# A change to a kernel

A Trainium2 kernel in raw Bass. Each change is traced through the code before it is run; then its result is given, and at the end why.

## The inputs

From the reference program:

~~~python
kernel_name = 'mk_conv_seq_d1_conv_nhwc128_r2_d59a15'
~~~

The reference program's inputs, by name, type and shape:

~~~text
x: float32 [32, 32, 32, 64]
L0_conv_ln1_g: float32 [64]
L0_conv_ln1_b: float32 [64]
L0_conv_qkv_w: float32 [64, 192]
L0_conv_qkv_b: float32 [192]
L0_conv_proj_w: float32 [64, 64]
L0_conv_proj_b: float32 [64]
L0_conv_rpb: float32 [225, 4]
L0_conv_ln2_g: float32 [64]
L0_conv_ln2_b: float32 [64]
L0_conv_fc1_w: float32 [64, 256]
L0_conv_fc1_b: float32 [256]
L0_conv_fc2_w: float32 [256, 64]
L0_conv_fc2_b: float32 [64]
~~~

## The kernel

This version passes the check below. Parts that the changes do not touch are left out, as marked.

~~~python
from contextlib import ExitStack
import numpy as np
import concourse.bass as bass
from concourse import mybir
F32, F32R, I32 = mybir.dt.float32, mybir.dt.float32r, mybir.dt.int32
ACT = mybir.ActivationFunctionType
ALU = mybir.AluOpType
AXX = mybir.AxisListType.X
P = 128
BATCH, SIDE, C = 32, 32, 64
WIN, SHIFT, HEADS = 8, 4, 4
HD = C // HEADS
N = WIN * WIN
FF = 4 * C
GI = P // SIDE
GROUPS = BATCH // GI
ROW = SIDE * C
PIECE = WIN * C
PIECES = ROW // PIECE
STEPS = 2 * GI
PAIRS = STEPS * GROUPS
BANK = 512
IMG = 4 * P
S = GROUPS * PIECES
# ... lines 25 to 31 stand in the diff
    at = np.stack(np.meshgrid(np.arange(WIN), np.arange(WIN), indexing="ij")).reshape(2, -1)
    rel = (at[:, :, None] - at[:, None, :]).transpose(1, 2, 0) + (WIN - 1)
    index = rel[..., 0] * (2 * WIN - 1) + rel[..., 1]
    return index[BY_COLUMN][:, BY_COLUMN]
def shift_masks():
    region = np.zeros((SIDE, SIDE), np.int32)
    parts = (slice(0, -WIN), slice(-WIN, -SHIFT), slice(-SHIFT, None))
    for a, hs in enumerate(parts):
        for b, ws in enumerate(parts):
            region[hs, ws] = 3 * a + b
    k = SIDE // WIN
    win = region.reshape(k, WIN, k, WIN).transpose(0, 2, 1, 3).reshape(k, k, N)[:, :, BY_COLUMN]
    out = np.zeros((2, N, 2, 2, N), np.float32)
    for v, wi in enumerate((0, k - 1)):
        for wj in range(k):
# ... lines 47 to 90 stand in the diff
            return ctx.enter_context(nc.sbuf_tensor(name, [P, *shape], dtype))
        def sem(name):
            return ctx.enter_context(nc.semaphore(name))
        def psum(name, banks):
            return ctx.enter_context(nc.psum_tensor(name, [P, banks * BANK], F32))
# ... lines 96 to 102 stand in the diff
        xT = [sb(f"xT{i}", GI * IMG) for i in range(2)]
        qT = [sb(f"qT{i}", IMG) for i in range(2)]
        kT = [sb(f"kT{i}", IMG) for i in range(2)]
        kX = [sb(f"kX{i}", 2, IMG) for i in range(2)]
        vX = [sb(f"vX{i}", 32, VW) for i in range(2)]
        probs = [sb(f"probs{i}", 2 * BANK) for i in range(4)]
        probsT = [sb(f"probsT{i}", 2 * BANK) for i in range(2)]
        o_rows = [sb(f"o_rows{i}", 2 * P) for i in range(2)]
        oT = [sb(f"oT{i}", GI * IMG) for i in range(2)]
        negmax = [sb(f"negmax{i}", 16) for i in range(2)]
        inverse = [sb(f"inverse{i}", 16) for i in range(2)]
        squares = [sb(f"squares{i}", PIECE) for i in range(2)]
        stat_sum = sb("stat_sum", SIDE)
        stat_mean = sb("stat_mean", SIDE)
        stat_sq = sb("stat_sq", SIDE)
        stat_var = sb("stat_var", SIDE)
        stat_rstd = sb("stat_rstd", SIDE)
        minus_half = sb("minus_half", SIDE)
        one_over_c = sb("one_over_c", SIDE)
        eps = sb("eps", SIDE)
        ident = sb("ident", P)
        v_bias = sb("v_bias", P)
        y_bias = sb("y_bias", C)
        y_upper = sb("y_upper", C)
        pick = sb("pick", P)
        pick_r = sb("pick_r", P, dtype=F32R)
        y_rows = sb("y_rows", BANK, dtype=F32R)
        bias = sb("bias", 3, BANK)
        params = sb("params", sum(width for _, width in PARAM_COLUMNS))
        def param(name):
            at = 0
            for other, width in PARAM_COLUMNS:
                if other == name:
                    return params[:, at:at + width]
                at += width
# ... lines 138 to 144 stand in the diff
        w1 = sb("w1", FF)
        bqkv = sb("bqkv", 2)
        bf1 = sb("bf1", 2)
        xT2 = [sb(f"xT2_{i}", BANK) for i in range(2)]
        y2T = [sb(f"y2T{i}", BANK) for i in range(2)]
        hidden = [[probs[2 * i + half] for half in range(2)] for i in range(2)]
        xT2_bank = [scores[:, 0:BANK], scores[:, BANK:2 * BANK]]
        fc1_bank = [trans, outs2]
        fc2_bank, y2_bank = work
        x_loaded, params_in = [sem(f"x_loaded{i}") for i in range(2)], sem("params_in")
        pool_ready, zeroed, vX_zeroed = sem("pool_ready"), sem("zeroed"), sem("vX_zeroed")
        params_ready, bias_made = sem("params_ready"), sem("bias_made")
        y_bias_summed, y_bias_made = sem("y_bias_summed"), sem("y_bias_made")
        upper_made, rows_made = sem("upper_made"), sem("rows_made")
        w1_ready, biases_summed = sem("w1_ready"), sem("biases_summed")
        scores_ready, scores_taken = sem("scores_ready"), sem("scores_taken")
        negmax_ready, shifted, probs_ready = sem("negmax_ready"), sem("shifted"), sem("probs_ready")
# ... lines 162 to 169 stand in the diff
        ln_rstd, xn_ready = sem("ln_rstd"), sem("xn_ready")
        xT2_ready, xT2_copied = sem("xT2_ready"), sem("xT2_copied")
        fc1_ready, gelu_done = sem("fc1_ready"), sem("gelu_done")
        fc2_ready, y2T_copied = sem("fc2_ready"), sem("y2T_copied")
        y2_ready, out_ready, stored = sem("y2_ready"), sem("out_ready"), sem("stored")
        xn_v = xn[:, :].rearrange("q (p c w f) -> q p c w f", p=2, c=WIN, w=2)
        def first_half(G, i):
            before = (i - 1) % PIECES
            return (xn_v[:, before // 2, SHIFT:WIN, before % 2, :],
                    x[:, G * ROW + i * PIECE:][:, 0:SHIFT * C], i * WIN, SHIFT)
# ... lines 180 to 182 left out
        def halves(G, i):
            found = [first_half(G, i)] if i else []
# ... lines 185 to 195 left out
        def rows_of(hbm, g, c0=0, c1=SIDE):
            for a in range(GI):
                for r0, r1, s0 in ((0, SIDE - SHIFT, SHIFT), (SIDE - SHIFT, SIDE, 0)):
                    rows = hbm[g * GI + a:g * GI + a + 1, s0:s0 + r1 - r0, c0:c1]
                    yield (x[SIDE * a + r0:SIDE * a + r1, g * ROW + c0 * C:g * ROW + c1 * C],
                           rows.rearrange("o r c f -> (o r) (c f)"))
        @block.sync
        def _(sp):
            def load(g):
                if g >= 2:
                    sp.wait_ge(x_loaded[g % 2], 16 * COPIES * (g // 2))
                for dst, src in rows_of(x_d, g):
# ... lines 208 to 215 stand in the diff
                                     kT[par][C * (1 - w) + odd:C * (2 - w):2, :])\
                          .then_inc(kX_loaded[par], 16)
            load(0)
            sp.dma_start(params[:, :], params_d).then_inc(params_in, 16)
            load(1)
            sp.wait_ge(zeroed, 2)
# ... lines 222 to 228 stand in the diff
                if n >= 0 and s == 2 and g + 3 < GROUPS:
                    load(g + 3)
            stores = 0
            for g in range(GROUPS):
                last = g == GROUPS - 1
                for i in range(PIECES):
                    if i < PIECES - 1 and not last:
                        continue
                    sp.wait_ge(out_ready, PIECES * g + i + 1)
                    c0, c1 = (WIN * i, WIN * (i + 1)) if last else (0, SIDE)
                    for src, dst in rows_of(out_d, g, c0, c1):
                        sp.dma_start(dst, src).then_inc(stored, 16)
                        stores += 1
            sp.wait_ge(stored, 16 * stores)
        @block.gpsimd
        def _(pool):
# ... lines 245 to 247 left out
            nc.gpsimd.memset(ident[:, :], 0.0).then_inc(pool_ready, 1)
            pool.wait_ge(pool_ready, 1)
            nc.gpsimd.affine_select(out=ident[:, :], in_=ident[:, :], compare_op=ALU.not_equal,
                                    fill=1.0, base=0, pattern=[[-1, P]], channel_multiplier=1)\
# ... lines 252 to 254 left out
            def mean(sums, means, cols):
# ... lines 256 to 259 left out
            def rstd(u, j):
# ... lines 261 to 267 left out
            def centre(dst, src, c0, n):
                m = stat_mean[:, c0:c0 + n].unsqueeze(2).to_broadcast([P, n, C])
                return nc.gpsimd.tensor_tensor(dst, src.rearrange("q (a f) -> q a f", f=C), m, ALU.add)
            def scale(u, j):
# ... lines 272 to 274 left out
                nc.gpsimd.tensor_tensor(chunk, chunk, r, ALU.mult).then_inc(xn_ready, 1)
            def centre2(s):
                r = s % PIECES
                mean(S + s + 1, MEANS + s + 1, slice(r * WIN, (r + 1) * WIN))
                if s >= PIECES:
                    pool.wait_ge(xT2_ready, s - 3)
                centre(xn[:, r * PIECE:(r + 1) * PIECE].rearrange("q (a f) -> q a f", f=C),
                       x[:, s * PIECE:(s + 1) * PIECE], r * WIN, WIN).then_inc(ln_centred, 1)
            mean(PIECES, 1, slice(0, SIDE))
            centre(*first_half(0, 0))
            centre(*second_half(0, 0)).then_inc(ln_centred, 1)
            centre(*first_half(0, 1)).then_inc(ln_centred, 1)
            for j in range(PIECES):
                rstd(j, j)
            def shift_pair(n):
                pool.wait_ge(negmax_ready, n + 1)
                top = negmax[n % 2][:, :].unsqueeze(2).to_broadcast([P, 16, N])
                e = probs[n % 4][:, :].rearrange("q (a m) -> q a m", m=N)
                nc.gpsimd.tensor_tensor(e, e, top, ALU.add).then_inc(shifted, 1)
            def norm(n):
                for group, i in ln_at("scale", n):
                    scale(PIECES * group + i, i)
                for group, i in ln_at("mean", n):
                    if group < GROUPS:
                        a, b = ((0, 2), None, (2, 3), (3, 4))[i]
                        mean(PIECES * group + b, means_before(group, i), slice(a * WIN, b * WIN))
# ... lines 301 to 314 stand in the diff
                for group, j in ln_at("rstd", n):
                    rstd(PIECES * group + j, j)
            for n in range(PAIRS):
                shift_pair(n)
                norm(n)
            for s in range(S - 2):
                if s + 4 < S:
                    centre2(s + 4)
                if s + 3 >= PIECES and s + 3 < S:
                    rstd(S + s + 3, (s + 3) % PIECES)
        @block.vector
        def _(dve):
# ... lines 327 to 330 left out
            def square_sum(u, r):
                dve.wait_ge(ln_squares, u + 1)
                nc.vector.tensor_reduce(stat_sq[:, r * WIN:(r + 1) * WIN],
                                        squares[r % 2][:, :].rearrange("q (a f) -> q a f", f=C),
                                        AXX, ALU.add).then_inc(ln_sq, 1)
            def scale_rows(u, j):
# ... lines 337 to 339 left out
                nc.vector.tensor_tensor(chunk, chunk, r, ALU.mult).then_inc(xn_ready, 1)
# ... lines 341 to 349 left out
            done = nc.vector.memset(pick[32:33, :], 1.0)
            done.then_inc(zeroed, 1)
# ... lines 352 to 355 left out
            for half, i in ((second_half, 1), (first_half, 2), (second_half, 2), (first_half, 3),
                            (second_half, 3)):
                dst, src, c0, n = half(0, i)
                done = nc.vector.tensor_tensor(
                    dst, src.rearrange("q (a f) -> q a f", f=C),
                    stat_mean[:, c0:c0 + n].unsqueeze(2).to_broadcast([P, n, C]), ALU.add)
                if half == second_half and i > 1:
                    done.then_inc(ln_centred, 1)
# ... lines 364 to 370 left out
            dve.wait_ge(y_bias_summed, 1)
            nc.vector.tensor_tensor(y_bias[:, :], outs[:, 0:C], bproj[:, :], ALU.add)\
              .then_inc(y_bias_made, 1)
            for j in range(PIECES):
# ... lines 375 to 381 left out
                for at in ((0, 1), (2,))[j]:
                    nc.vector.tensor_tensor(
                        bias[:, at, :].rearrange("q (h p m) -> q h p m", h=HEADS, p=2), r, m,
                        ALU.add).then_inc(bias_made, 1)
            def make_rows():
# ... lines 387 to 399 left out
                nc.vector.tensor_scalar(w1[:, :], w1raw[:, :], gain[:, 1:2], None, ALU.mult)\
                  .then_inc(w1_ready, 1)
            dve.wait_ge(bias_made, 3)
            def bias_and_max(n):
                k = n % 2
                e = probs[n % 4]
                dve.wait_ge(scores_ready, n + 1)
                nc.vector.tensor_tensor(
                    e[:, :].rearrange("q (u a m) -> q a u m", u=2, a=2),
                    scores[:, :].rearrange("q (a u m) -> q a u m", a=2, u=2),
                    bias[:, k:k + 2, :].rearrange("q u (a m) -> q a u m", a=2), ALU.add)\
                  .then_inc(scores_taken, 1)
                dve.wait_ge(scores_taken, n + 1)
                nc.vector.tensor_reduce(negmax[n % 2][:, :], e[:, :].rearrange("q (a m) -> q a m", m=N),
                                        AXX, ALU.max, negate=True).then_inc(negmax_ready, 1)
            def divide(n):
                o = outs[:, 0:16 * (HD + 1)].rearrange("q (t d) -> q t d", d=HD + 1)
                dve.wait_ge(outs_ready, n + 1)
                nc.vector.reciprocal(inverse[n % 2][:, :], o[:, :, HD]).then_inc(inverse_ready, 1)
                dve.wait_ge(inverse_ready, n + 1)
                nc.vector.tensor_tensor(o_rows[n % 2][:, :].rearrange("q (t d) -> q t d", d=HD),
                                        o[:, :, 0:HD],
                                        inverse[n % 2][:, :].unsqueeze(2).to_broadcast([P, 16, HD]),
                                        ALU.mult).then_inc(outs_taken, 1)
            def norm(n):
                for group, i in ln_at("square_sum", n):
                    square_sum(PIECES * group + i, i)
                for group, i in ln_at("sum", n):
                    if group == GROUPS:
                        sum2(i)
                        continue
                    if i == 0:
                        dve.wait_ge(x_loaded[group % 2], 16 * COPIES * (group // 2 + 1))
                        dve.wait_ge(ln_mean, means_before(group - 1, 3))
                    row_sum(x[:, group * ROW + i * PIECE:][:, 0:PIECE], i)
# ... lines 435 to 468 stand in the diff
                    dst = x[:, (s - 3) * PIECE:(s - 2) * PIECE]
                    nc.vector.tensor_tensor(dst, y2_bank[:, :], dst, ALU.add).then_inc(out_ready, 1)
                if s + 4 < S:
                    sum2(s + 4)
                if PIECES <= s + 2 < S:
                    scale_rows(S + s + 2, (s + 2) % PIECES)
                if PIECES <= s + 3 < S:
                    square_sum(S + s + 3, (s + 3) % PIECES)
        @block.scalar
        def _(act):
            def square(u, j, centred):
                act.wait_ge(ln_centred, centred)
                if u >= 2:
                    act.wait_ge(ln_sq, u - 1)
# ... lines 483 to 510 stand in the diff
            nc.scalar.activation(bqkv[:, 1:2], scores[:, 1:2], ACT.Copy).then_inc(params_ready, 1)
            nc.scalar.activation(v_bias[:, :], scores[:, 2:3].to_broadcast([P, P]), ACT.Copy)\
              .then_inc(params_ready, 1)
            nc.scalar.activation(bqkv[:, 0:1], scores[:, 0:1], ACT.Copy, scale=float(HD) ** -0.5)\
              .then_inc(params_ready, 1)
            nc.scalar.activation(bf1[:, :], scores[:, 3:5], ACT.Copy).then_inc(params_ready, 1)
# ... lines 517 to 523 left out
            def copy_trans(n):
                act.wait_ge(trans_ready, n + 1)
                nc.scalar.activation(probsT[n % 2][:, :], trans[:, :], ACT.Copy)\
                  .then_inc(trans_copied, 1)
            def copy_oT(n):
                act.wait_ge(oT_ready, n + 1)
                g, s = divmod(n, STEPS)
                dst = oT[g % 2][:, :].rearrange("q (a i r) -> q i a r", i=2 * STEPS, r=WIN)
                nc.scalar.activation(
                    dst[:, 2 * s:2 * s + 2],
                    outsT[:, 0:2 * P].rearrange("q (i a r) -> q i a r", i=2, r=WIN), ACT.Copy)\
                  .then_inc(oT_copied, 1)
            for n in range(PAIRS + TAIL):
                if n < PAIRS:
                    exp(n)
                for group, j in ln_at("square", n):
                    u = PIECES * group + j
# ... lines 541 to 553 stand in the diff
                  .then_inc(xT2_copied, 1)
            def gelu(s):
                for half in range(2):
                    act.wait_ge(fc1_ready, 2 * s + half + 1)
                    nc.scalar.activation(hidden[s % 2][half][:, :], fc1_bank[half][:, :],
                                         ACT.Gelu_apprx_tanh, bias=bf1[:, half:half + 1])\
# ... lines 560 to 565 left out
            for s in range(S + 1):
# ... lines 567 to 570 left out
                if PIECES <= s + 3 < S:
                    square(S + s + 3, (s + 3) % PIECES, S + s + 4)
                if s:
                    copy_y2T(s - 1)
        @block.tensor
        def _(pe):
# ... lines 577 to 626 stand in the diff
                mm(scores[:, t:t + 1], wraw[:, t, :], shift[:, 0:1], stop=False)
                mm(scores[:, t:t + 1], ident[:, :], bqkv_raw[:, t:t + 1], start=False)
            for t in range(2):
                mm(scores[:, 3 + t:4 + t], w1raw[0:C, t * P:(t + 1) * P], shift[0:C, 1:2], stop=False)
                done = mm(scores[:, 3 + t:4 + t], ident[:, :], bf1_raw[:, t:t + 1], start=False)
            done.then_inc(biases_summed, 1)
            def warm(n):
# ... lines 634 to 653 stand in the diff
                    for p in range(2):
                        at = (2 * k + u) * P + p * N
                        for w in range(2):
                            for hh in range(2):
                                rows = slice(32 * (2 * w + hh), 32 * (2 * w + hh + 1))
                                out = scores[w * N:(w + 1) * N, hh * BANK + u * 256:][:, 0:256]\
                                    .rearrange("q (h p m) -> q p h m", h=2, p=2)[:, p]
                                done = mm(out, qT[two][rows, at:at + N], kX[two][rows, :, at:at + N])
                done.then_inc(scores_ready, 1)
            def transpose_probs(n):
                pe.wait_ge(probs_ready, n + 1)
                if n:
                    pe.wait_ge(trans_copied, n)
                for t in range(8):
                    done = nc.tensor.transpose(trans[:, t * P:(t + 1) * P],
                                               probs[n % 4][:, t * P:(t + 1) * P], ident[:, :])
                done.then_inc(trans_ready, 1)
            def weigh(n):
                image, k = divmod(n, 2)
                if k == 0:
                    copied("V", image // GI, image % GI)
                pe.wait_ge(trans_copied, n + 1)
                if n:
                    pe.wait_ge(outs_taken, n)
                else:
                    pe.wait_ge(y_bias_made, 1)
                for u in range(2):
# ... lines 681 to 690 stand in the diff
                if n:
                    pe.wait_ge(oT_copied, n)
                for u in range(2):
                    done = nc.tensor.transpose(outsT[:, u * P:(u + 1) * P],
                                               o_rows[n % 2][:, u * P:(u + 1) * P], ident[:, :])
                done.then_inc(oT_ready, 1)
            def transpose_piece(s):
                pe.wait_ge(xn_ready, S + s + 1)
                if s >= 2:
                    pe.wait_ge(xT2_copied, s - 1)
                else:
                    pe.wait_ge(scores_taken, PAIRS)
                for k in range(4):
                    at = s % PIECES * PIECE + k * P
                    done = nc.tensor.transpose(xT2_bank[s % 2][:, k * P:(k + 1) * P],
                                               xn[:, at:at + P], ident[:, :])
                done.then_inc(xT2_ready, 1)
            score(0)
            for n in range(PAIRS + TAIL):
# ... lines 710 to 737 stand in the diff
                    if s:
                        pe.wait_ge(gelu_done, 2 * s - 1 + half)
                    for w in range(2):
                        rows = slice(C * w, C * (w + 1))
                        done = mm(fc1_bank[half][:, w * BANK:(w + 1) * BANK],
                                  w1[rows, half * P:(half + 1) * P], xT2[s % 2][rows, :])
                    done.then_inc(fc1_ready, 1)
            def fc2(s):
                if s:
                    pe.wait_ge(y2T_copied, s)
                for half in range(2):
                    pe.wait_ge(gelu_done, 2 * s + half + 1)
                    for w in range(2):
                        done = mm(fc2_bank[C * w:C * (w + 1), :], w2[:, half, :],
                                  hidden[s % 2][half][:, w * BANK:(w + 1) * BANK], start=half == 0,
                                  stop=half == 1)
                done.then_inc(fc2_ready, 1)
            def transpose_y2(s):
# ... lines 756 to 758 left out
                for k in range(4):
                    done = nc.tensor.transpose(y2_bank[:, k * P:(k + 1) * P],
                                               y2T[s % 2][:, k * P:(k + 1) * P], ident[:, :])
                done.then_inc(y2_ready, 1)
# ... lines 763 to 770 left out
                    transpose_y2(s - 2)
def pack_params(ln1_g, ln1_b, qkv_w, qkv_b, proj_w, proj_b, rpb, ln2_g, ln2_b, fc1_w, fc1_b, fc2_w,
                fc2_b):
    def twice(a):
        return np.concatenate([a, a])
    turns = np.arange(C).reshape(2, 2, HD).transpose(0, 2, 1).reshape(-1)
# ... lines 777 to 794 stand in the diff
    import concourse.bacc as bacc
    from concourse.bass_utils import run_bass_kernel_spmd
    x = np.ascontiguousarray(inputs["x"])
    params = pack_params(**{name.removeprefix("L0_conv_"): np.asarray(a)
                            for name, a in inputs.items() if name != "x"})
    nc = bacc.Bacc("TRN2", target_bir_lowering=False, num_devices=1)
# ... lines 801 to 806 left out
~~~

## The check

Each version is built for the chip and then run in the instruction-level simulator with its race detector on. The run must end, and the outputs must be finite and agree with the reference within bounds. A version can fail by a data race, a semaphore race, a deadlock, NaN or inf, wrong values, a read of memory that it has not written, or a refusal by the build. The simulator fills memory that was never written with NaN and refuses most reads of bytes that still belong to an earlier tile.

## Change 1, to the kernel above

~~~diff
--- before.py
+++ after.py
@@ -25,7 +25,6 @@
 EPS = 1e-5
 NEG = -1e9
 UPPER = -(1 << 12)
-TAIL = 3
 VW = 2 * (HD + 1)
 BY_COLUMN = np.arange(N).reshape(WIN, WIN).T.reshape(-1)
 def rel_pos_index():
@@ -47,44 +46,48 @@
             differ = win[wi, wj][:, None] != win[wi, wj][None, :]
             out[wj % 2, :, v, wj // 2, :] = np.where(differ, NEG, 0.0)
     return out.reshape(P, 2 * P)
+TR, PV, OUT = 1, 2, 3
+TAIL = OUT + 1
 def group_tasks(first, last):
-    tasks = [(1, "K", 2), (1, "Q", 2), (1, "V", 1), (3, "K", 3), (3, "Q", 3), (3, "V", 2), (5, "V", 3)]
+    tasks = [(1, "QK", 2), (1.5, "V", 1), (3, "QK", 3), (3.5, "V", 2), (5.5, "V", 3)]
     if not last:
-        xt, at = ((4, 5, 6, 6), 6.5) if first else ((2, 3, 4, 5), 5.5)
-        tasks += [(xt[j], "XT", j) for j in range(4)]
-        tasks += [(at, "K", GI), (at, "Q", GI), (7, "K", GI + 1), (7, "Q", GI + 1), (7, "V", GI)]
+        tasks += [(5, "XT", 0), (6, "XT", 1), (6.5, "QK", GI)] if first else \
+                 [(2, "XT", 0), (4, "XT", 1), (5, "QK", GI)]
+        tasks += [(7, "QK", GI + 1), (7.5, "V", GI)]
     if not first:
-        tasks += [(2.5, "Y", 0), (4.5, "Y", 1), (6.5, "Y", 2), (7.5, "Y", 3)]
-    rank = {"XT": 0, "K": 1, "Q": 1, "V": 2, "Y": 4}
-    return sorted(tasks, key=lambda task: (task[0], rank[task[1]]))
+        tasks += [(4.5, "Y", 0), (6.5, "Y", 1)]
+    return sorted(tasks)
 def all_tasks():
-    found = [(-1, "XT", 0, j) for j in range(4)] + [(-1, k, 0, 0) for k in "KQV"]
-    found += [(-1, k, 0, 1) for k in "KQ"]
+    found = [(-1, "XT", 0, 0), (-1, "XT", 0, 1), (-1, "QK", 0, 0), (-1, "V", 0, 0), (-1, "QK", 0, 1)]
     for g in range(GROUPS):
         for s, kind, i in group_tasks(g == 0, g == GROUPS - 1):
             of = g + 1 if kind == "XT" or i >= GI else g - 1 if kind == "Y" else g
             found.append((STEPS * g + s, kind, of, i % GI))
-    return found + [(PAIRS + 2.5, "Y", GROUPS - 1, j) for j in range(4)]
+    return found + [(PAIRS + OUT + 0.5, "Y", GROUPS - 1, w) for w in range(2)]
 TASKS = all_tasks()
-PLACE = {task[1:]: (t % 2, t // 2) for t, task in enumerate(TASKS)}
+BEFORE = {task[1:]: before[1:] for before, task in zip(TASKS, TASKS[1:])}
+COUNT = {task[1:]: sum(other[1] == task[1] for other in TASKS[:t + 1]) for t, task in enumerate(TASKS)}
 def tasks_at(n):
     return [task[1:] for task in TASKS if task[0] == n]
-LN_STEPS = {"sum": (-3, -3, -2, -1), "mean": (-3, None, -2, -1), "centre": (-3, -3, -2, -1),
-            "square": (-1, 0, 1, 2), "square_sum": (-1, 0, 1, 2), "rstd": (0, 1, 2, 3),
-            "scale": (1, 2, 3, 4)}
-LN_STEPS_FIRST = {"sum": (0, 0, 0, 1), "mean": (0, None, 1, 1), "centre": (0, 0, 1, 1),
-                  "square": (1, 1, 2, 2), "square_sum": (1, 2, 2, 3), "rstd": (2, 3, 3, 4),
+LN_STEPS = {"sum": (-4, -4, -3, -2), "mean": (-4, None, -3, -2), "centre": (-4, -4, -3, -2),
+            "square": (-2, -1, 0, 1), "square_sum": (-1, 0, 1, 2), "rstd": (-1, 0, 1, 2),
+            "scale": (0, 1, 2, 3)}
+LN_STEPS_FIRST = {"sum": (0, 0, 1, 1), "mean": (0, None, 1, 1), "centre": (0, 0, 1, 1),
+                  "square": (1, 2, 2, 3), "square_sum": (2, 3, 3, 4), "rstd": (2, 3, 3, 4),
                   "scale": (3, 4, 4, 5)}
+LN_STEPS_SECOND = {"sum": (-2, -2, -2, -1), "mean": (-2, None, -2, -1), "centre": (-2, -2, -2, -1),
+                   "square": (-1, -1, 0, 0), "square_sum": (0, 0, 1, 1), "rstd": (0, 0, 1, 1),
+                   "scale": (1, 1, 2, 2)}
 def ln_at(stage, n):
     found = []
     for group in range(1, GROUPS + 1):
-        steps = LN_STEPS_FIRST if group == 1 else LN_STEPS
+        steps = LN_STEPS_FIRST if group == 1 else LN_STEPS_SECOND if group == 2 else LN_STEPS
         found += [(group, i) for i, at in enumerate(steps[stage])
                   if at is not None and STEPS * (group - 1) + at == n]
     return found
 PARAM_COLUMNS = [("wqkv", 3 * P), ("gain", 2), ("shift", 2), ("bqkv", 3), ("bf1", 2), ("bproj", C),
-                 ("bf2", 1), ("rpb", HEADS * N), ("mask", 2 * P), ("wproj", P), ("w1", 2 * P),
-                 ("w2", 2 * C), ("proj", C)]
+                 ("bf2", 1), ("rpb", HEADS * N), ("mask", 2 * P), ("proj", C), ("w1", 2 * P),
+                 ("w2", 2 * C)]
 def build(nc, x_d, params_d, out_d):
     with ExitStack() as ctx:
         def sb(name, *shape, dtype=F32):
@@ -96,7 +99,8 @@
         scores = psum("scores", 2)
         trans = psum("trans", 2)
         outs2 = psum("outs", 2)
-        work = [psum(f"work{i}", 1) for i in range(2)]
+        work2 = psum("work", 2)
+        work = [work2[:, 0:BANK], work2[:, BANK:2 * BANK]]
         outs, outsT = outs2[:, 0:BANK], outs2[:, BANK:2 * BANK]
         x = sb("x", GROUPS * ROW)
         xn = sb("xn", ROW)
@@ -138,7 +142,7 @@
         wraw = param("wqkv").rearrange("q (t o) -> q t o", t=3)
         w1raw = param("w1")
         w2 = param("w2").rearrange("q (t o) -> q t o", t=2)
-        wproj, rpb, mask = param("wproj"), param("rpb"), param("mask")
+        rpb, mask = param("rpb"), param("mask")
         gain, shift, bqkv_raw, bf1_raw = (param(k) for k in ("gain", "shift", "bqkv", "bf1"))
         bproj, bf2, proj = param("bproj"), param("bf2"), param("proj")
         wqkv = sb("wqkv", 3, P)
@@ -162,8 +166,10 @@
         trans_ready, trans_copied = sem("trans_ready"), sem("trans_copied")
         outs_ready, inverse_ready, outs_taken = sem("outs_ready"), sem("inverse_ready"), sem("outs_taken")
         oT_ready, oT_copied = sem("oT_ready"), sem("oT_copied")
-        work_ready = [sem(f"work_ready{i}") for i in range(2)]
-        work_taken = [sem(f"work_taken{i}") for i in range(2)]
+        work_ready = {kind: sem(f"{kind}_ready") for kind in ("XT", "QK", "V", "Y")}
+        xT_copied, k_copied, q_copied = sem("xT_copied"), sem("k_copied"), sem("q_copied")
+        v_copied, y_added = sem("v_copied"), sem("y_added")
+        work_taken = {"XT": xT_copied, "QK": q_copied, "V": v_copied, "Y": y_added}
         kX_loaded = [sem(f"kX_loaded{i}") for i in range(2)]
         ln_sum, ln_mean, ln_centred = sem("ln_sum"), sem("ln_mean"), sem("ln_centred")
         ln_squares, ln_sq, ln_var = sem("ln_squares"), sem("ln_sq"), sem("ln_var")
@@ -208,8 +214,7 @@
                     sp.dma_start(dst, src).then_inc(x_loaded[g % 2], 16)
             def spread_keys(of, i):
                 par = i % 2
-                b, before = PLACE["K", of, i]
-                sp.wait_ge(work_taken[b], before + 1)
+                sp.wait_ge(k_copied, COUNT["QK", of, i])
                 for w in range(2):
                     for odd in range(2):
                         sp.dma_start(kX[par][C * w + odd:C * (w + 1):2, odd, :],
@@ -222,7 +227,7 @@
             for n in range(-1, PAIRS):
                 g, s = divmod(n, STEPS)
                 for kind, of, i in tasks_at(n) + tasks_at(n + 0.5):
-                    if kind == "K":
+                    if kind == "QK":
                         spread_keys(of, i)
                 if n < 0:
                     load(2)
@@ -301,14 +306,11 @@
                 for group, i in ln_at("centre", n):
                     if group == GROUPS:
                         if i == 0:
-                            for j in range(PIECES):
-                                b, before = PLACE["XT", GROUPS - 1, j]
-                                pool.wait_ge(work_ready[b], before + 1)
+                            pool.wait_ge(work_ready["XT"], COUNT["XT", GROUPS - 1, 1])
                         centre2(i)
                         continue
-                    for j in ((0, 1), (), (2,), (3,))[i]:
-                        b, before = PLACE["XT", group - 1, j]
-                        pool.wait_ge(work_ready[b], before + 1)
+                    if i in (0, 2):
+                        pool.wait_ge(work_ready["XT"], COUNT["XT", group - 1, i // 2])
                     for half in halves(group, i):
                         done = centre(*half)
                     done.then_inc(ln_centred, 1)
@@ -435,34 +437,32 @@
             def sum2(s):
                 dve.wait_ge(ln_mean, MEANS + max(s - 3, 0))
                 row_sum(x[:, s * PIECE:(s + 1) * PIECE], s % PIECES)
-            def add_y(of, j):
-                b, before = PLACE["Y", of, j]
-                dve.wait_ge(work_ready[b], before + 1)
-                w, c0 = j // 2, (j % 2) * SHIFT
-                src = work[b][:, :].rearrange("q (c p f) -> q c p f", c=4, p=2)
+            def add_y(of, w):
+                dve.wait_ge(work_ready["Y"], COUNT["Y", of, w])
                 rows = x[:, of * ROW:(of + 1) * ROW]
-                if (w, c0) != (1, SHIFT):
-                    col = WIN * w + c0 + SHIFT
-                    dst = rows.rearrange("q (p c f) -> q c p f", p=2, f=C)[:, col:col + SHIFT]
-                    nc.vector.tensor_tensor(dst, src, dst, ALU.add).then_inc(work_taken[b], 1)
+                if w == 0:
+                    dst = rows.rearrange("q (p c) -> q p c", p=2)[:, :, SHIFT * C:SHIFT * C + PIECE]
+                    src = work2[:, :].rearrange("q (p c) -> q p c", p=2)
+                    nc.vector.tensor_tensor(dst, src, dst, ALU.add).then_inc(y_added, 1)
                     return
-                for p, col in ((0, 2 * WIN), (1, 0)):
-                    dst = rows[:, col * C:(col + SHIFT) * C].rearrange("q (c f) -> q c f", f=C)
-                    done = nc.vector.tensor_tensor(dst, src[:, :, p, :], dst, ALU.add)
-                done.then_inc(work_taken[b], 1)
+                for bank, c0, col, n in ((0, 0, WIN + SHIFT, WIN), (1, 0, SIDE - SHIFT, SHIFT),
+                                         (1, SHIFT, 0, SHIFT)):
+                    dst = rows[:, col * C:(col + n) * C]
+                    done = nc.vector.tensor_tensor(dst, work[bank][:, c0 * C:(c0 + n) * C], dst,
+                                                   ALU.add)
+                done.then_inc(y_added, 1)
             for n in range(PAIRS + TAIL):
                 if n < PAIRS:
                     bias_and_max(n)
-                if 0 <= n - 2 < PAIRS:
-                    divide(n - 2)
+                if 0 <= n - OUT < PAIRS:
+                    divide(n - OUT)
                 norm(n)
                 if n == 0:
                     make_rows()
                 for kind, of, i in tasks_at(n + 0.5):
                     if kind == "Y":
                         add_y(of, i)
-            for b in range(2):
-                dve.wait_ge(work_taken[b], sum(PLACE[task[1:]][0] == b for task in TASKS))
+            dve.wait_ge(y_added, COUNT["Y", GROUPS - 1, 1])
             for s in range(S + 3):
                 if s >= 3:
                     dve.wait_ge(y2_ready, s - 2)
@@ -483,28 +483,27 @@
                 nc.scalar.activation(squares[j % 2][:, :], xn[:, j * PIECE:(j + 1) * PIECE], ACT.Square,
                                      scale=float(C) ** -0.5).then_inc(ln_squares, 1)
             def take(kind, of, i):
-                b, before = PLACE[kind, of, i]
-                act.wait_ge(work_ready[b], before + 1)
-                src, par = work[b], i % 2
+                par = i % 2
+                act.wait_ge(work_ready[kind], COUNT[kind, of, i])
                 if kind == "XT":
-                    p, c0 = i // 2, i % 2 * 4
                     dst = xT[of % 2][:, :].rearrange("q (i p c r) -> q p c i r", p=2, r=WIN, c=WIN)
-                    done = nc.scalar.activation(
-                        dst[:, p, c0:c0 + 4],
-                        src[:, :].rearrange("q (c i r) -> q c i r", c=4, r=WIN), ACT.Copy)
-                elif kind == "Q":
-                    done = nc.scalar.activation(qT[par][:, :], src[:, :], ACT.Identity,
-                                                bias=bqkv[:, 0:1], scale=float(HD) ** -0.5)
-                elif kind == "K":
-                    done = nc.scalar.activation(kT[par][:, :], src[:, :], ACT.Identity,
-                                                bias=bqkv[:, 1:2])
+                    nc.scalar.activation(dst[:, i],
+                                         work2[:, :].rearrange("q (c i r) -> q c i r", c=WIN, r=WIN),
+                                         ACT.Copy).then_inc(xT_copied, 1)
+                elif kind == "QK":
+                    nc.scalar.activation(kT[par][:, :], work[1], ACT.Identity, bias=bqkv[:, 1:2])\
+                      .then_inc(k_copied, 1)
+                    nc.scalar.activation(qT[par][:, :], work[0], ACT.Identity, bias=bqkv[:, 0:1],
+                                         scale=float(HD) ** -0.5).then_inc(q_copied, 1)
                 elif kind == "V":
                     for p in range(2):
                         half = slice(N * p, N * (p + 1))
+                        src = work2[half, :].rearrange("q (w a) -> q w a", w=2)[:, :, 0:4 * C]
+                        dst = vX[par][half, :, (HD + 1) * p:(HD + 1) * p + HD]
                         done = nc.scalar.activation(
-                            vX[par][half, :, (HD + 1) * p:(HD + 1) * p + HD],
-                            src[half, :].rearrange("q (a d) -> q a d", d=HD), ACT.Copy)
-                done.then_inc(work_taken[b], 1)
+                            dst.rearrange("q (w a) d -> q w a d", w=2),
+                            src.rearrange("q w (a d) -> q w a d", d=HD), ACT.Copy)
+                    done.then_inc(v_copied, 1)
             for j in range(PIECES):
                 square(j, j, PIECES)
             act.wait_ge(biases_summed, 1)
@@ -541,13 +540,13 @@
                     square(u, j, u + 1 if group == GROUPS else PIECES * group + CENTRED[j])
                 for kind, of, i in tasks_at(n):
                     take(kind, of, i)
-                if n < PAIRS:
-                    copy_trans(n)
+                if 0 <= n - TR < PAIRS:
+                    copy_trans(n - TR)
+                if 0 <= n - OUT < PAIRS:
+                    copy_oT(n - OUT)
                 for kind, of, i in tasks_at(n + 0.5):
                     if kind != "Y":
                         take(kind, of, i)
-                if 0 <= n - 2 < PAIRS:
-                    copy_oT(n - 2)
             def copy_xT2(s):
                 act.wait_ge(xT2_ready, s + 1)
                 nc.scalar.activation(xT2[s % 2][:, :], xT2_bank[s % 2], ACT.Copy)\
@@ -577,50 +576,50 @@
             def mm(out, lhsT, rhs, start=True, stop=True):
                 return nc.tensor.matmul(out, lhsT, rhs, start=start, stop=stop)
             def copied(kind, of, i):
-                b, before = PLACE[kind, of, i]
-                pe.wait_ge(work_taken[b], before + 1)
-            def free(b, before):
-                if before:
-                    pe.wait_ge(work_taken[b], before)
-            def queries_and_keys(of, i):
-                places = [PLACE[kind, of, i] for kind in "QK"]
-                if i == 0:
-                    for j in range(4):
-                        copied("XT", of, j)
-                for b, before in places:
-                    free(b, before)
-                for w in range(2):
-                    rows = slice(C * w, C * (w + 1))
-                    for t, (b, _) in enumerate(places):
-                        half = w if t == 0 else 1 - w
-                        done = mm(work[b][C * half:C * (half + 1), :], wqkv[rows, t, C * w:C * (w + 1)],
-                                  xT[of % 2][rows, i * IMG:(i + 1) * IMG])
-                        if w:
-                            done.then_inc(work_ready[b], 1)
+                pe.wait_ge(work_taken[kind], COUNT[kind, of, i])
             def fill(kind, of, i):
-                b, before = PLACE[kind, of, i]
-                out = work[b]
-                free(b, before)
+                if (kind, of, i) in BEFORE:
+                    copied(*BEFORE[kind, of, i])
                 if kind == "XT":
-                    pe.wait_ge(xn_ready, PIECES * of + i + 1)
-                    for k in range(4):
-                        jj = 4 * i + k
-                        done = nc.tensor.transpose(out[:, k * P:(k + 1) * P],
-                                                   xn[:, jj * P:(jj + 1) * P], ident[:, :])
+                    for half in range(2):
+                        pe.wait_ge(xn_ready, PIECES * of + 2 * i + half + 1)
+                        for k in range(4):
+                            jj = 8 * i + 4 * half + k
+                            done = nc.tensor.transpose(work[half][:, k * P:(k + 1) * P],
+                                                       xn[:, jj * P:(jj + 1) * P], ident[:, :])
+                elif kind == "QK":
+                    if i == 0:
+                        copied("XT", of, 1)
+                    for w in range(2):
+                        rows = slice(C * w, C * (w + 1))
+                        for t in range(2):
+                            half = w if t == 0 else 1 - w
+                            done = mm(work[t][C * half:C * (half + 1), :],
+                                      wqkv[rows, t, C * w:C * (w + 1)],
+                                      xT[of % 2][rows, i * IMG:(i + 1) * IMG])
                 elif kind == "V":
-                    for k in range(4):
-                        at = i * IMG + k * P
-                        done = mm(out[:, k * P:(k + 1) * P], xT[of % 2][:, at:at + P], wqkv[:, 2, :])
+                    for wi in range(4):
+                        for p in range(2):
+                            at = i * IMG + wi * P + p * N
+                            for w in range(2):
+                                rows = slice(C * w, C * (w + 1))
+                                done = mm(work[w][N * p:N * (p + 1), wi * C:(wi + 1) * C],
+                                          xT[of % 2][rows, at:at + N], wqkv[rows, 2, C * w:C * (w + 1)])
                 elif kind == "Y":
                     if i == 0:
                         pe.wait_ge(rows_made, 2)
                         pe.wait_ge(oT_copied, STEPS * (of + 1))
-                    mm(out[:, :], pick_r[:, :], y_rows[:, :], stop=False)
-                    for k in range(4):
-                        jj = 4 * i + k
-                        done = mm(out[:, k * P:(k + 1) * P], oT[of % 2][:, jj * P:(jj + 1) * P],
-                                  wproj[:, :], start=False, stop=k == 3)
-                done.then_inc(work_ready[b], 1)
+                    for p in range(2):
+                        mm(work[p], pick_r[:, :], y_rows[:, :], stop=False)
+                    for c in range(WIN):
+                        for half in range(2):
+                            at = (WIN * i + c) * P + half * C
+                            for p in range(2):
+                                rows = slice(C * p, C * (p + 1))
+                                done = mm(work[p][C * half:C * (half + 1), c * C:(c + 1) * C],
+                                          oT[of % 2][rows, at:at + C], proj[rows, :], start=False,
+                                          stop=c == WIN - 1)
+                done.then_inc(work_ready[kind], 1)
             pe.wait_ge(params_in, 16)
             pe.wait_ge(pool_ready, 2)
             for t in range(3):
@@ -634,20 +633,17 @@
                 for _ in range(n):
                     mm(trans[:, 0:BANK], ident[:, :], params[:, 0:BANK])
             pe.wait_ge(params_ready, 5)
-            mm(outs[:, 0:C], v_bias[:, :], proj[:, :]).then_inc(y_bias_summed, 1)
+            mm(outs[:, 0:C], v_bias[0:C, :], proj[0:C, :]).then_inc(y_bias_summed, 1)
             for kind, of, i in tasks_at(-1):
-                if kind == "Q":
-                    queries_and_keys(of, i)
-                elif kind != "K":
-                    if kind == "XT":
-                        warm(2 if i == 0 else 1)
-                    fill(kind, of, i)
+                if kind == "XT":
+                    warm(2)
+                fill(kind, of, i)
             def score(n):
                 image, k = divmod(n, 2)
                 two = image % 2
                 if k == 0:
                     pe.wait_ge(kX_loaded[two], 16 * KX_DMAS * (image // 2 + 1))
-                    copied("Q", image // GI, image % GI)
+                    copied("QK", image // GI, image % GI)
                 if n:
                     pe.wait_ge(scores_taken, n)
                 for u in range(2):
@@ -681,10 +677,10 @@
                     for h in range(HEADS):
                         for w in range(2):
                             at = (u * HEADS + h) * P + w * N
-                            row = ((2 * k + u) * 2 + w) * HEADS + h
-                            to = (u * HEADS + h) * VW
-                            done = mm(outs[w * N:(w + 1) * N, to:to + VW],
-                                      probsT[n % 2][:, at:at + N], vX[image % 2][:, row, :])
+                            row = (w * 4 + 2 * k + u) * HEADS + h
+                            out = outs[w * N:(w + 1) * N, u * HEADS * VW:(u + 1) * HEADS * VW]\
+                                .rearrange("q (p h d) -> q p h d", p=2, h=HEADS)[:, :, h]
+                            done = mm(out, probsT[n % 2][:, at:at + N], vX[image % 2][:, row, :])
                 done.then_inc(outs_ready, 1)
             def transpose_o(n):
                 pe.wait_ge(outs_taken, n + 1)
@@ -710,28 +706,21 @@
                 if n + 1 < PAIRS:
                     score(n + 1)
                 for kind, of, i in tasks_at(n):
-                    if kind == "Q":
-                        queries_and_keys(of, i)
-                    elif kind in ("XT", "V"):
-                        fill(kind, of, i)
-                if 0 <= n - 1 < PAIRS:
-                    weigh(n - 1)
-                if n < PAIRS:
-                    transpose_probs(n)
-                if 0 <= n - 2 < PAIRS:
-                    transpose_o(n - 2)
+                    fill(kind, of, i)
+                if 0 <= n - PV < PAIRS:
+                    weigh(n - PV)
+                if 0 <= n - TR < PAIRS:
+                    transpose_probs(n - TR)
+                if 0 <= n - OUT < PAIRS:
+                    transpose_o(n - OUT)
                 for kind, of, i in tasks_at(n + 0.5):
-                    if kind == "Q":
-                        queries_and_keys(of, i)
-                    elif kind == "Y":
-                        fill(kind, of, i)
+                    fill(kind, of, i)
                 if n in (PAIRS, PAIRS + 1):
                     transpose_piece(n - PAIRS)
             pe.wait_ge(w1_ready, 1)
             pe.wait_ge(trans_copied, PAIRS)
             pe.wait_ge(oT_copied, PAIRS)
-            for b in range(2):
-                pe.wait_ge(work_taken[b], sum(PLACE[task[1:]][0] == b for task in TASKS))
+            copied("Y", GROUPS - 1, 1)
             def fc1(s):
                 pe.wait_ge(xT2_copied, s + 1)
                 for half in range(2):
@@ -777,18 +766,16 @@
     order = np.stack([turns, turns, np.arange(C)]) + C * np.arange(3)[:, None]
     qkv_w, qkv_b = qkv_w[:, order.reshape(-1)], qkv_b[order.reshape(-1)]
     wqkv = np.zeros((2, C, 3, 2, C), np.float32)
-    wproj = np.zeros((HEADS, 2, HD, 2, C), np.float32)
     for k in range(2):
         wqkv[k, :, :, k] = qkv_w.reshape(C, 3, C)
-        wproj[:, k, :, k] = proj_w.reshape(HEADS, HD, C)
     columns = {
-        "wqkv": wqkv.reshape(P, 3 * P), "w1": twice(fc1_w), "wproj": wproj.reshape(P, P),
+        "wqkv": wqkv.reshape(P, 3 * P), "w1": twice(fc1_w), "proj": twice(proj_w),
         "w2": fc2_w.reshape(2, P, C).transpose(1, 0, 2).reshape(P, 2 * C),
         "gain": twice(np.stack([ln1_g, ln2_g], 1)), "shift": twice(np.stack([ln1_b, ln2_b], 1)),
         "bqkv": twice(qkv_b.reshape(3, C).T), "bf1": fc1_b.reshape(2, P).T,
         "bproj": np.tile(proj_b, (P, 1)), "bf2": twice(fc2_b[:, None]),
         "rpb": twice(rpb[rel_pos_index()].transpose(0, 2, 1).reshape(N, HEADS * N)),
-        "mask": shift_masks(), "proj": np.concatenate([proj_w, np.zeros((C, C), np.float32)]),
+        "mask": shift_masks(),
     }
     return np.ascontiguousarray(np.concatenate([columns[name] for name, _ in PARAM_COLUMNS], 1))
 def kernel(**inputs):
~~~

### Trace

1. Hunks in order.
 - `TAIL` becomes `OUT + 1` = 4, with TR, PV, OUT = 1, 2, 3.
 - The task table is regrouped (XT by halves, QK merged, Y by w); `PLACE` gives way to `BEFORE` and `COUNT`; the `LN_STEPS` tables are retimed, with a `LN_STEPS_SECOND`.
 - `PARAM_COLUMNS` drops `wproj`; `proj` becomes doubled.
 - `work2` spans two banks, and `work` is its two halves.
 - Semaphores become one ready and one taken per kind, plus `k_copied`.
 - SP `spread_keys`, Pool centre waits, DVE `add_y` and `divide`, ACT `take`, `copy_trans` and `copy_oT` follow.
 - PE `fill`, `weigh` output layout, `y_bias` matmul, loop lags and final wait follow.
 - `pack_params` follows.

2. Table. GROUPS = 8, STEPS = 8, PAIRS = 64. A middle group gives QK2 1, V1 1.5, XT0 2, QK3 3, V2 3.5, XT1 4, Y0 4.5, QK(next 0) 5, V3 5.5, Y1 6.5, QK(next 1) 7, V(next 0) 7.5. No times tie. Final Ys sit at 67.5, and the last loop trip is n = 67. Each key of `COUNT` and `BEFORE` exists; the first XT has no predecessor.

3. Are the two work banks protected? Each fill runs `copied(*BEFORE[kind, of, i])`, a strict chain. For QK the taken semaphore is `q_copied`, yet ACT also reads `work[1]` for K. The K activation is issued first, and the Trainium skill's PSUM page calls the ScalarE queue strict FIFO, so Q's completion follows K's read. `y_added` is on the last of three DVE adds, on an engine that page calls strict FIFO too. Closed.

4. XT: `jj = 8 * i + 4 * half + k` lands at column block 4*half+k of `work2`, which is c; `dst[:, i]` is [128, 8, 16, 8] and the source has the same shape. ACT reads across two banks; the Trainium skill's advanced-details page allows one instruction to read several PSUM banks.

5. QK buffers. QK2 at trip 1 overwrites `qT[0]`, `kT[0]` and `kX[0]`. `score(1)` is issued in trip 0 and `score(2)` before the fill in trip 1, so image 0 is finished when `work_ready["QK"]` rises. QK(next 0) at trip 5 follows `score(5)` of trip 4; at trip 7 QK(next 1) follows `score(7)` of trip 6. The old kT's DMA has landed because the score waited on `kX_loaded`. SP waits on `k_copied`, raised by the copy it reads. Closed.

6. V: `work[w][N * p:N * (p + 1), wi * C:(wi + 1) * C]` gives row index (w*4+wi)*4+h, matching `row = (w * 4 + 2 * k + u) * HEADS + h`. Row tiles w go to different banks, the condition the tiling rule asks for. ACT reads only the 256 written columns per bank: both sides are [64, 2, 16, 16]. Is `vX` overwritten early? V1 at 1.5 follows the weighs of the preceding image 3 at trips 0 and 1; V2 at 3.5 follows image 0's at 2 and 3; V3 at 5.5 follows 4 and 5; V(next 0) follows 6 and 7. Each just clears.

7. Lags. PE trip n does score(n+1), fills, weigh(n-2), transpose_probs(n-1), transpose_o(n-3). `weigh(n-2)` needs `trans_copied` n-1, from `copy_trans(n-2)` in ACT trip n-1. It needs `outs_taken` n-2, from `divide(n-3)` in DVE trip n, which waits for weigh(n-3) of PE trip n-1. `copy_trans(n)` overwrites `probsT[n%2]` after transpose_probs(n), which PE issues after weigh(n-2). `probs[n%4]` is reused after transpose_probs(n-4) in trip n-3, while score(n) is in trip n-1. `o_rows[n%2]`: transpose_o(n-2) in PE trip n+1 precedes weigh(n) in trip n+2. No cycle or overlap. At the end copy_oT(63) is in trip 66, before Y's wait for 64 in trip 67.

8. Norm, group 1: centres 0,0,1,1, squares 1,2,2,3, sums 2,3,3,4. Square 6 in ACT trip 2 needs `ln_sq` 5, from square_sum(4) in DVE trip 2, whose input came in ACT trip 1. Square 7 in trip 3 needs square_sum(5) in DVE trip 3; DVE's divide(0) there needs weigh(0) of PE trip 2, which depends on ACT trip 1. Scales 3,4,4,5 precede XT at 5 and 6.

9. Group 2: sums and centres at 6,6,6,7. Pool's centre 2 in trip 6 waits for XT(1,1), filled in PE trip 6 after score(7), which depends on DVE's bias_and_max(6), already past Pool's part. xn_ready 8 came from Pool trip 5. Squares 7,7,8,8, sums 8,8,9,9, scales 9,9,10,10, XT at 10 and 12. Square 11 in ACT trip 8 needs square_sum(9) in DVE trip 8, fed by ACT trip 7. Closed.

10. Later groups: centres at base-4, -4, -3, -2, with the earlier XT at base-6 and base-4; scales 0..3 and XT at +2 and +4. For group 8, centre2(0) in trip 52 waits for XT(7,1) in PE trip 52, whose scales ended in Pool trip 51. `add_y` blocks DVE at the end of a trip, but `divide` and `norm` of that trip precede it, so PE and ACT can reach the Y fill.

11. Y values. New `weigh` output orders outs as (u p h d), so o transposes to partition p*64+h*16+d, matching doubled `proj[rows, :]`. The bias matmul starts all 512 columns of each bank, then each block adds once with `start=False`. Row tiles p hit different banks. Shifted column 16p+8w+c+4: w=0 gives 4..11 and 20..27, the strided slice; w=1 gives 12..19, 28..31 and 0..3, the three adds. Each add has one PSUM input. The `v_bias[0:C]` product avoids the doubled half. How `y_rows` is filled is left out; the 64-wide `y_bias` is its period by name only.

12. Is the new matmul operand legal? `out` is [64, 2, 17] with strides 68 and 1, while `vX[image % 2][:, row, :]` is [128, 34]. The counts agree, 34 each, and both innermost runs stay within one bank. Whether the builder insists on equal dims is not printed, and the Trainium skill does not say. This stays a residual risk, not a finding.

13. Tail: `fc2_bank, y2_bank = work` now hold slices, indexed the same way. PE waits `copied("Y", GROUPS - 1, 1)` before reusing them. `wproj` has no remaining printed use.

14. No failing place was found. The riskiest new accesses are the V copies into `vX`, closed by weigh preceding the .5 fills on PE, and the reordered `weigh` output, closed by matching element counts and `proj` rows. The forecast is a pass, with a build refusal on mismatched dims as the main residual.

Verdict before the run: it passes the check (chance of passing: 82 in 100).

### Result

The version failed with a data race.

~~~text
RaceCondition: Single-core race (core 0)
WRITE(negmax0) without proper synchronization with prior op READ(negmax0) which is Pool instruction #25, but this WRITE is only synchronized with Pool instructions through #24.
Prior Instruction I-419 :  PL TensorTensor wait:S[negmax_ready]>=1 out=[dt.float32@probs0_set:[[1024, 128], [1, 1024]]] in=[dt.float32@probs0_set:[[1024, 128], [1, 1024]], dt.float32@negmax0_set:[[16, 128], [1, 16], [0, 64]]] op=AluOpType.add  update:S[shifted]++1
Current Instruction I-1215 : DVE TensorReduce wait:S[scores_taken]>=3 out=[dt.float32@negmax0_set:[[16, 128], [1, 16]]] in=[dt.float32@probs2_set:[[1024, 128], [64, 16], [1, 64]]] op=AluOpType.max axis=AxisListType.X negate=True  update:S[negmax_ready]++1
~~~

## Trying a fix

The message sets `shift_pair(0)`, Pool #25 (`negmax_ready` >= 1), which reads `negmax0`, against the `tensor_reduce` of `bias_and_max(2)` (`scores_taken` >= 3), which rewrites it; DVE knows Pool only through #24. Before the change, PE ran `transpose_probs(0)` in trip 0, behind exp and likely its wait on `shifted`, then `score(2)` in trip 1, so `scores_ready` 3 covered the read. `transpose_probs(n - TR)` with TR = 1 moves that transpose behind `score(2)`, in trip 1. The order now reaches only pair n-3, while `negmax[n % 2]` needs pair n-2. `probs`, four deep, still suffices. A repair that keeps two `negmax` slots must order the reduce after `shift_pair(n - 2)`: waiting for `shifted` >= n-1 does so, keeping the new lags and needing no further buffer.

~~~diff
--- before.py
+++ after.py
@@ -412,4 +412,6 @@
                     bias[:, k:k + 2, :].rearrange("q u (a m) -> q a u m", a=2), ALU.add)\
                   .then_inc(scores_taken, 1)
+                if n >= 2:
+                    dve.wait_ge(shifted, n - 1)
                 dve.wait_ge(scores_taken, n + 1)
                 nc.vector.tensor_reduce(negmax[n % 2][:, :], e[:, :].rearrange("q (a m) -> q a m", m=N),
~~~

Count n-1 of `shifted` is raised by `shift_pair(n - 2)`, so its read ends before the reduce writes. Pool reaches that pair through norms of trips up to n-3, whose printed waits need no later DVE work, so no cycle appears. No memory or semaphore is added. The main risk is a second race hidden by this one, in the retimed norm stages or left-out lines, or wrong Y values. Chance of passing: 77 in 100.

The patched version passed the check.

The patched version passes, so no second fault shows in the simulator; it was not run on a chip. The patch cures the fault: count n-1 of `shifted` marks the end of exactly the missing read of the slot. It gives up only the freedom to start the reduce of pair n before Pool's shift of pair n-2 has ended. The same wait in PE's `score(n)` would also order it, untested. That exp waits on `shifted` rests on left-out lines, as the try marks with "likely".

## Why change 1 failed

A slot may be rewritten only after its last reader is known finished; the rule comes from the code and the message. Before the change PE's wait on `probs_ready` carried that knowledge to DVE for every pair. Other waits carry it in some trips only: for pair 2 the old `square_sum` of trip 1 also waited for ACT's square behind `exp(1)`, and the new `LN_STEPS_FIRST` moves it to trip 2. So the try's "only pair n-3" holds for the path through the transpose, not for every trip. The Trainium skill's architecture page calls unsynchronized access to the same memory a real hazard, so a chip could shift by the wrong maximum (not run).

The trace in hindsight. Step 7 went wrong. It checked `probsT[n%2]`, `probs[n%4]` and `o_rows[n%2]`, then wrote "No cycle or overlap." It never visited `negmax[n % 2]`, although `shift_pair` and `bias_and_max` print both accesses.

Its own schedule held the answer: "PE trip n does score(n+1), fills, weigh(n-2), transpose_probs(n-1)". The arithmetic that clears the four-slot `probs` fails the two-slot `negmax`.

Step 14 fails with it: it says no failing place was found and ranks the `vX` copies and the reordered `weigh` output as riskiest. Step 12's doubt about operand dimensions did not materialize; the patched version keeps that operand and passes.

To carry over. When a change delays a pipeline stage, recheck every rotating buffer whose reuse was ordered through that stage's wait, including small ones between two other engines. Compare the slot count with the newest reader the remaining waits prove finished.
